# A change to a kernel

A Trainium2 kernel in raw Bass. Each change is traced through the code before it is run; then its result is given, and at the end why.

## The inputs

The reference program's inputs, by name, type and shape:

~~~text
x: float32 [128, 768]
src: int32 [2176]
dst: int32 [2176]
edge_attr_256: float32 [2176, 256]
L0_gnn_Wn: float32 [768, 768]
L0_gnn_bn: float32 [768]
L0_gnn_We: float32 [768, 256]
L0_gnn_be: float32 [768]
L0_gnn_W1: float32 [3, 768, 1536]
L0_gnn_b1: float32 [3, 768]
L0_gnn_ln_g: float32 [3, 768]
L0_gnn_ln_b: float32 [3, 768]
L0_gnn_W2: float32 [3, 768, 768]
L0_gnn_b2: float32 [3, 768]
L0_gnn_Wqkv: float32 [2304, 768]
L0_gnn_bqkv: float32 [2304]
L0_gnn_Wo: float32 [768, 768]
L0_gnn_bo: float32 [768]
L1_gnn_W: float32 [64, 64]
L1_gnn_attn_l: float32 [1, 12, 64]
L1_gnn_attn_r: float32 [1, 12, 64]
L1_gnn_W_res: float32 [64, 64]
L2_gnn_W1: float32 [768, 768]
L2_gnn_att_src1: float32 [768]
L2_gnn_att_dst1: float32 [768]
L2_gnn_b1: float32 [768]
L2_gnn_W2: float32 [768, 768]
L2_gnn_att_src2: float32 [768]
L2_gnn_att_dst2: float32 [768]
L2_gnn_b2: float32 [768]
L3_gnn_W1: float32 [768, 1024]
L3_gnn_a_src1: float32 [4, 256]
L3_gnn_a_dst1: float32 [4, 256]
L3_gnn_b1: float32 [1024]
L3_gnn_g1: float32 [1024]
L3_gnn_be1: float32 [1024]
L3_gnn_Wr1: float32 [768, 1024]
L3_gnn_br1: float32 [1024]
L3_gnn_W2: float32 [1024, 768]
L3_gnn_a_src2: float32 [1, 768]
L3_gnn_a_dst2: float32 [1, 768]
L3_gnn_b2: float32 [768]
L3_gnn_g2: float32 [768]
L3_gnn_be2: float32 [768]
L3_gnn_Wr2: float32 [1024, 768]
L3_gnn_br2: float32 [768]
~~~

## The kernel

This version passes the check below. Parts that the changes do not touch are left out, as marked.

~~~python
import concourse.bass as bass
from concourse import mybir
from contextlib import ExitStack
F32 = mybir.dt.float32
BF16 = mybir.dt.bfloat16
F32R = mybir.dt.float32r
I32 = mybir.dt.int32
ALU = mybir.AluOpType
ACT = mybir.ActivationFunctionType
AX = mybir.AxisListType
P = 128
D = 768
# ... lines 13 to 15 left out
KC = D // P
HALF = D // 2
HC = 3
LAYERS = 3
# ... lines 20 to 23 left out
K3 = D3 // P
# ... lines 25 to 27 left out
UNIT = 1536
# ... lines 29 to 31 left out
U_G1, U_R1, U_G2, U_R2, U_END = 54, 58, 62, 66, 70
# ... lines 33 to 73 left out
ROW_LEN = [sum(n for _, n in g) for g in ROWS]
ROW_COLS = [n // P for n in ROW_LEN]
ROW_AT = {}
# ... lines 77 to 81 left out
COL_BE, COL_C1B, COL_G1G, COL_G1B, COL_LNG = 0, KC, 2 * KC, 2 * KC + K3, 2 * KC + 2 * K3
COL_LNB = COL_LNG + LAYERS * KC
COL_R1B = COL_LNB + LAYERS * KC
COLS = COL_R1B + K3
ATT_AT = {"c1": (0, 2 * D), "c2": (2 * D, 2 * D), "g1": (4 * D, 2 * D3), "g2": (4 * D + 2 * D3, 2 * D)}
CONV = {"c1": 0, "c2": 1, "g1": 2, "g2": 4}
# ... lines 88 to 93 stand in the diff
    ctx = ExitStack()
    with ctx:
        def sb(name, shape, dt=F32):
            return ctx.enter_context(nc.sbuf_tensor(name, shape, dt))
        sems = {}
        def sem(name):
            if name not in sems:
                sems[name] = ctx.enter_context(nc.semaphore(name))
            return sems[name]
# ... lines 103 to 108 left out
        def rounded(at, n):
            if at < REGION * UNIT:
                return lows_r[:, at:at + n]
            return highs_r[:, at - REGION * UNIT:at - REGION * UNIT + n]
# ... lines 113 to 116 left out
        row3 = sb("row3", [P, max(ROW_LEN)], BF16)
# ... lines 118 to 120 left out
        warm = sb("warm", [P, 512], BF16)
        ident = sb("ident", [P, P])
# ... lines 123 to 138 left out
        actT = sb("actT", [P, KC, P])
        hidT, (bias_high,) = sb_under("hidT", [P, K3, P], [("bias_high", [P, D3], F32R)])
        norm, (first_high,) = sb_under("norm", [P, D3], [("first_high", [P, K3, P], F32R)])
# ... lines 142 to 151 left out
        rstd = sb("rstd", [P, 1])
# ... lines 153 to 162 left out
        deep_high, deep_low = (act_parts[:, i * D3:(i + 1) * D3].rearrange("p (k n) -> p k n", k=K3) for i in (1, 2))
# ... lines 164 to 183 left out
        q_nat, k_nat, v_nat = (part(A0 + i * D, D) for i in range(3))
# ... lines 185 to 198 left out
        bank = [ctx.enter_context(nc.psum_tensor(f"bank{i}", [P, 512], F32)) for i in range(8)]
        A, T, G = bank[0:4], bank[4:6], bank[6:8]
# ... lines 201 to 210 left out
        def _(sp):
# ... lines 212 to 218 left out
            def load_vectors(name):
                at, n = ATT_AT[name]
                sp.dma_start(att[name], att_in[:, at:at + n].partition_broadcast(P)).then_inc(sem(name + "_att_in"), 16)
# ... lines 222 to 234 left out
            at = col = 0
# ... lines 236 to 240 left out
            for j in range(REGION):
# ... lines 242 to 248 left out
                if j == 2:
# ... lines 250 to 254 left out
                    g, at = ROW_AT["ln2b"]
                    sp.dma_start(row3[ROW_BASE[g] + 3:ROW_BASE[g] + 6, ROW_AT["r2b"][1]:ROW_AT["r2b"][1] + D],
                                 scratch[:, ROW_LEN[0] + at:ROW_LEN[0] + at + D]).then_inc(sem("rows_ready"), 16)
# ... lines 258 to 292 left out
            sp.wait_ge(sem("out_proj"), 2)
# ... lines 294 to 315 left out
        def _(pool):
            pool.memset(warm[:, :], 0.0).then_inc(sem("warm"), 1)
# ... lines 318 to 332 left out
            def reciprocal_deviation(n):
                pool.wait_ge(sem("ln_var"), n + 1)
                pool.tensor_tensor(rstd[:, :], mv[:, 1:2], mhalf[:, :], ALU.pow).then_inc(sem("ln_rstd"), 1)
# ... lines 336 to 347 left out
            for u in POOL_LOWS:
                pool.wait_ge(sem("late_high"), LATE.index(u) + 1)
                pool.tensor_tensor(rounded(place(u), UNIT), ring[:, place(u):place(u) + UNIT],
# ... lines 351 to 354 left out
        @block.tensor
        def _(pe):
            def keep_warm(bank_, n):
                for _ in range(n):
                    pe.matmul(bank_[:, :], warm[:, 0:P], warm[:, :], start=True, stop=True)
            def arrived(u, j):
                pe.wait_ge(sem(f"weights{j}_in"), 16 * (u // REGION + (1 if j < PRELUDE else 0)))
            def add_row(dst, name, at, n, start=False, stop=True, open_group=False):
                g, off = ROW_AT[name]
# ... lines 364 to 375 stand in the diff
                    u = u0 + b // UNIT
                    if b % UNIT == 0 or k == ks[0]:
                        arrived(u, u % REGION)
                    if ready is not None:
                        ready(k)
                    o = place(u) + b % UNIT
                    mm = pe.matmul(bank_[:, 0:w], lhsT[:, k, :], ring[:, o:o + w],
                                   start=(k == 0), stop=(stop and k == chunks - 1))
                return mm
            def project(u0, banks, lhsT, chunks, done, row=None, at=0, more=None, w=HALF, ready=None):
                for half in range(2):
                    mm = products(u0, banks[half], lhsT, chunks, half, w, range(chunks),
                                  ready if half == 0 else None, stop=row is None)
                    if row is not None:
                        mm = add_row(banks[half], row, at + half * w, w)
                    mm.then_inc(sem(done), 1)
                    if more is not None:
                        more(half)
            def layer_unit(l, j):
# ... lines 395 to 401 stand in the diff
                    for k in ks:
                        b = (half * chunks + k) * w
                        u = u0 + b // UNIT
                        wh, wl = late_rounded(u, b % UNIT, w), place(u) + b % UNIT
                        if ready is not None:
                            ready(which, k)
                        if which == "high":
                            if (b % UNIT == 0 or k == ks[0]) and u in LATE:
                                pe.wait_ge(sem(low_signal(u)[0]), low_signal(u)[1])
# ... lines 411 to 426 stand in the diff
                    if more is not None:
                        more(half)
            def node_bias_row(half):
                pe.wait_ge(sem("bias_low"), 1)
                w = slice(half * HALF, (half + 1) * HALF)
# ... lines 432 to 434 left out
            def halves_of_actT(n):
                def ready(k):
                    if k % HC == 0:
                        pe.wait_ge(sem("actT"), n + k // HC)
                return ready
            def transposes(src, banks, done, per=HC, n=KC):
                for c in range(n):
                    mm = pe.transpose(banks[c // per][:, (c % per) * P:(c % per + 1) * P],
                                      src[:, c * P:(c + 1) * P], ident[:, :])
                    if c % per == per - 1:
                        mm.then_inc(sem(done), 1)
            def graph_sums(i):
                pe.wait_ge(sem("features_high"), i + 1)
                for k in range(EDGE_CUTS[i], EDGE_CUTS[i + 1]):
                    pe.matmul(A[2][:, 0:P + DE], dst_hot[:, k, :], src_edge[:, k, :], start=(k == 0), stop=True,
                              skip_group_check=True)
            def edge_lows(i):
                pe.wait_ge(sem("features_low"), i + 1)
                for k in range(EDGE_CUTS[i], EDGE_CUTS[i + 1]):
                    mm = pe.matmul(A[2][:, P:P + DE], dst_hot[:, k, :], features_low[:, k, :], start=False, stop=True,
                                   skip_group_check=True)
# ... lines 456 to 468 left out
            pe.wait_ge(sem("warm"), 1)
            keep_warm(A[3], W_START)
            pe.wait_ge(sem("x_in"), 16)
            pe.wait_ge(sem("ident"), 1)
# ... lines 473 to 497 left out
            pe.transpose(G[1][:, 0:P], cnt, ident[:, :]).then_inc(sem("graph_T"), 1)
            pe.transpose(G[0][:, 0:P], edge_sum[:, 0:P], ident[:, :])
            pe.transpose(G[0][:, P:2 * P], edge_sum[:, P:2 * P], ident[:, :]).then_inc(sem("graph_T"), 1)
# ... lines 501 to 530 left out
            def low_products(bank_, b0, xs, ks):
                for k in ks:
                    _, low, _, ready = xs[k]
# ... lines 534 to 538 left out
            def after(*waits):
                def ready():
# ... lines 541 to 592 left out
            late_project(U_Q, A[0:2], (act_high, act_low), "q_proj", ready=
                         lambda which, k: pe.wait_ge(sem("act_" + which), 2 * LAYERS + k // HC + 1)
                         if k % HC == 0 else None)
            project(U_K, A[2:4], actT, KC, "k_proj", "bqkv", D, ready=halves_of_actT(3))
            def head_transposes(src, banks, done):
                for h in range(H0):
                    mm = pe.transpose(banks[h // 4][0:DH, (h % 4) * P:(h % 4 + 1) * P],
                                      src[:, h * DH:(h + 1) * DH], ident[:, :])
                    if h % 4 == 3:
                        mm.then_inc(sem(done), 1)
# ... lines 603 to 608 left out
            late_project(U_V, G, (act_high, act_low), "v_proj", "bqkv", 2 * D, more=between)
            for b in range(2):
                pe.wait_ge(sem("qT"), b + 1)
                pe.wait_ge(sem("kT"), b + 1)
                for h in range(4 * b, 4 * b + 4):
                    mm = pe.matmul(A[2 + b][:, (h % 4) * P:(h % 4 + 1) * P], qT[0:DH, h, :], kT[0:DH, h, :],
# ... lines 615 to 631 stand in the diff
                    mm = pe.matmul(A[b][:, (h % 4) * DH:(h % 4 + 1) * DH], probT[:, h, :],
                                   v_nat[:, h * DH:(h + 1) * DH], start=True, stop=True)
                mm.then_inc(sem("attn_psum"), 1)
            for half in range(2):
                pe.wait_ge(sem("attended"), half + 1)
                for c in range(HC):
                    cc = half * HC + c
                    mm = pe.transpose(A[2 + half][:, c * P:(c + 1) * P], norm[:, cc * P:(cc + 1) * P],
# ... lines 640 to 663 stand in the diff
            pe.wait_ge(sem("masks"), 1)
            pe.wait_ge(sem("w_lr"), 8)
            EB = [G[0], G[1], T[0]]
            for b in range(3):
                pe.matmul(EB[b][:, :], identb[:, :], mask1[:, :, :].rearrange("p h n -> p (h n)"),
                          start=True, stop=True)
                for h in range(4 * b, 4 * b + 4):
                    o = EB[b][:, (h % 4) * P:(h % 4 + 1) * P]
                    pe.matmul(o, w_l[:, h, :], actT[:, h // 2, :], start=False, stop=True, skip_group_check=True)
                    mm = pe.matmul(o, actT[:, h // 2, :], w_r[:, h, :], start=False, stop=True,
                                   skip_group_check=True)
# ... lines 675 to 728 left out
            def convolve(u0, banks, lhsT, name):
                products(u0, banks[0], lhsT, KC, 0, HALF, range(KC), stop=True).then_inc(sem(name + "_proj"), 1)
# ... lines 731 to 733 left out
                products(u0, banks[1], lhsT, KC, 1, HALF, [KC - 1], stop=True).then_inc(sem(name + "_proj"), 1)
                pe.wait_ge(sem("conv_alphaT"), CONV[name] + 1)
            x_transposes(1)
            pe.wait_ge(sem("actT"), 8)
            terms(actT, "c1")
            convolve(U_C1, A[0:2], actT, "c1")
# ... lines 740 to 742 left out
                pe.matmul(T[c // HC][:, (c % HC) * P:(c % HC + 1) * P], h_nat[:, c * P:(c + 1) * P],
                          alphaT4[:, 0, :], start=True, stop=True).then_inc(sem("c1_agg"), 1)
# ... lines 745 to 755 stand in the diff
                        b = (c // 4 * KC + k) * 512
                        if c % 4 == 0 and b % UNIT == 0:
                            arrived(U_R1 + b // UNIT, (U_R1 + b // UNIT) % REGION)
                        o = place(U_R1 + b // UNIT) + b % UNIT + c % 4 * P
                        mm = pe.matmul(A[2 + c // 4][:, (c % 4) * P:(c % 4 + 1) * P], ring[:, o:o + P],
                                       actT[:, k, :], start=(k == 0), stop=(k == KC - 1))
                    if c % 4 == 3:
                        mm.then_inc(sem("r1_proj"), 1)
            def pair_logits(p):
                pe.matmul(G[0][:, 0:2 * P], identb[:, :], mask2[:, 0:2, :].rearrange("p h n -> p (h n)"),
                          start=True, stop=False)
                pe.wait_ge(sem("conv_diag"), CONV["g1"] + p + 1)
                pe.matmul(G[0][:, 0:2 * P], onesf[:, :], diag4[:, 2 * p:2 * p + 2, :].rearrange("p h n -> p (h n)"),
# ... lines 769 to 774 left out
            def pair_aggregate(p):
                pe.wait_ge(sem("conv_h"), CONV_H["g1"] + p + 1)
                pe.wait_ge(sem("conv_alphaT"), CONV["g1"] + p + 1)
                for h in range(2):
                    mm = pe.matmul(T[p][:, h * O3:(h + 1) * O3], alphaT4[:, 2 * p + h, :],
                                   h_nat[:, (2 * p + h) * O3:(2 * p + h + 1) * O3], start=False, stop=True,
                                   skip_group_check=True)
                mm.then_inc(sem("g1_agg"), 1)
            x_transposes(2)
            late_products(U_G1, A[0], (act_high, act_low), KC, 0, 512, stop=True, ready=lambda which, k: pe.wait_ge(
                sem("act_" + which), 2 * LAYERS + 3 + k // HC) if k % HC == 0 else None).then_inc(sem("g1_proj"), 1)
            late_products(U_G1, A[1], (act_high, act_low), KC, 1, 512, ["high"])
            pair_logits(0)
            late_products(U_G1, A[1], (act_high, act_low), KC, 1, 512, ["low"], stop=True).then_inc(sem("g1_proj"), 1)
            pe.wait_ge(sem("actT"), 10)
# ... lines 790 to 808 left out
            deep = (deep_high, deep_low)
            for half in range(2):
                late_products(U_G2, T[half], deep, K3, half, HALF, ["high"],
                              None if half else lambda which, k: pe.wait_ge(sem("g1_outT"), k + 1))
            for half in range(2):
                late_products(U_G2, T[half], deep, K3, half, HALF, ["low"], stop=True, ready=None if half else (
# ... lines 815 to 827 stand in the diff
            second_residual(0, ["high"], range(6, K3))
            second_residual(0, ["low"])
            residual_rows(0).then_inc(sem("r2_proj"), 1)
            residual_rows(1)
            alpha_transposes(G[1], 1, "g2")
            second_residual(1, ["high"], range(2))
# ... lines 834 to 839 left out
            second_residual(1, ["low"]).then_inc(sem("r2_proj"), 1)
        @block.scalar
        def _(act):
            def copy_actT(n, banks=T):
                for half in range(2):
                    act.wait_ge(sem("actT_psum"), n + half + 1)
                    act.copy(actT[:, half * HC:(half + 1) * HC, :].rearrange("p k n -> p (k n)"),
                             banks[half][:, 0:HALF]).then_inc(sem("actT"), 1)
            def high_part(l, j):
                act.wait_ge(sem(f"weights{j}_in"), 16 * l + (32 if j < PRELUDE else 16))
                u = slice(j * UNIT, (j + 1) * UNIT)
                act.copy(highs_r[:, u], ring[:, u]).then_inc(sem("weight_high"), 1)
# ... lines 852 to 858 left out
            act.copy(ones_r[:, 0:P], onesf[:, :]).then_inc(sem("ones_r"), 1)
            copy_actT(0)
            act.wait_ge(sem("node_bias_in"), 32)
            act.copy(bias_high[0:1, 0:D], node_bias).then_inc(sem("bias_high"), 1)
            def feature_high(i):
                k = slice(EDGE_CUTS[i], EDGE_CUTS[i + 1])
                act.wait_ge(sem(f"edges{i}_in"), 16)
                act.copy(src_edge[:, k, P:P + DE], features[:, k, :]).then_inc(sem("features_high"), 1)
            def copy_nodes(half):
                act.wait_ge(sem("node_proj"), half + 1)
                act.copy(nodes[:, half * HALF:(half + 1) * HALF], A[half][:, 0:HALF]).then_inc(sem("nodes"), 1)
# ... lines 870 to 888 left out
            act.copy(graph_sum[:, :], A[2][:, 0:P + DE]).then_inc(sem("edge_sum"), 1)
            high_part(0, 1)
            act.wait_ge(sem("graph_T"), 2)
            act.copy(edge_sumT.rearrange("p k n -> p (k n)"), G[0][:, 0:2 * P]).then_inc(sem("edge_sumT"), 1)
            act.wait_ge(sem("wlr_psum"), 1)
            act.copy(degB[:, :], A[3][:, 0:P]).then_inc(sem("degB"), 1)
            act.copy(wlr[:, :], A[3][:, P:P + 2 * H1]).then_inc(sem("wlr"), 1)
            def layer(l):
# ... lines 897 to 912 left out
                for dst, done in ((hid_high, "hid_high"), (hidT, "hid_full")):
                    for c in range(KC):
                        act.wait_ge(sem("hidT_psum"), KC * l + (c + 1 if c < 2 else 4 if c < 4 else 6))
                        act.activation(dst[:, c, :], chunk_bank[l][c], ACT.Relu,
                                       bias=cols[:, COL_LNB + l * KC + c:COL_LNB + l * KC + c + 1],
                                       scale=cols[:, COL_LNG + l * KC + c:COL_LNG + l * KC + c + 1]
                                       ).then_inc(sem(done), 1)
# ... lines 920 to 924 left out
            def high_copies(n, banks, dst, src_ready, done):
                for half in range(2):
                    act.wait_ge(sem(src_ready), n + half + 1)
                    act.copy(dst[:, half * HC:(half + 1) * HC, :].rearrange("p k n -> p (k n)"),
                             banks[half][:, 0:HALF]).then_inc(sem(done), 1)
# ... lines 930 to 938 left out
            for half in range(2):
                act.wait_ge(sem("k_proj"), half + 1)
                act.copy(k_nat[:, half * HALF:(half + 1) * HALF], A[2 + half][:, 0:HALF]).then_inc(sem("k_nat"), 1)
            for u in range(U_WO, U_WO + 3):
                late_high(u)
            for b in range(2):
                act.wait_ge(sem("qT_psum"), b + 1)
                act.copy(qT[0:DH, 4 * b:4 * b + 4, :].rearrange("p h n -> p (h n)"), T[b][0:DH, :]
                         ).then_inc(sem("qT"), 1)
            for b in range(2):
                act.wait_ge(sem("kT_psum"), b + 1)
                act.copy(kT[0:DH, 4 * b:4 * b + 4, :].rearrange("p h n -> p (h n)"), A[b][0:DH, :]
                         ).then_inc(sem("kT"), 1)
# ... lines 952 to 957 stand in the diff
                act.activation(pb, pb, ACT.Exp).then_inc(sem("prob"), 1)
            act.wait_ge(sem("probT_psum"), 1)
            act.copy(probT[:, 0:4, :].rearrange("p h n -> p (h n)"), T[0][:, :]).then_inc(sem("probT"), 1)
            act.wait_ge(sem("probT_psum"), 2)
            act.copy(probT[:, 4:8, :].rearrange("p h n -> p (h n)"), T[1][:, :]).then_inc(sem("probT"), 1)
            high_copies(0, A[2:4], hid_high, "attnT_psum", "attnT_high")
            for i, w in enumerate((w_l, w_r)):
                for q in range(2):
                    s = slice(q * O1, (q + 1) * O1)
                    act.copy(w[s, 1 - q:H1:2, :], warm[s, 0:P].unsqueeze(1).broadcast_to([O1, H1 // 2, P])
                             ).then_inc(sem("w_lr"), 1)
# ... lines 969 to 974 stand in the diff
                act.wait_ge(sem("b1_max"), b + 1)
                for h in range(4 * b, 4 * b + 4):
                    ins = act.activation(e12[:, h, :], e12[:, h, :], ACT.Exp, bias=small[:, 16 + h:17 + h])
                ins.then_inc(sem("b1_exp"), 1)
            def copy_ft(b):
                act.wait_ge(sem("ft_psum"), b + 1)
                act.copy(h_nat[:, b * HALF:(b + 1) * HALF], A[b][:, 0:HALF]).then_inc(sem("ft"), 1)
# ... lines 982 to 1011 left out
            def copy_h(banks, w, half, name):
                act.wait_ge(sem(name + "_proj"), half + 1)
                act.copy(h_nat[:, half * w:(half + 1) * w], banks[half][:, 0:w]).then_inc(sem("conv_h"), 1)
# ... lines 1015 to 1027 left out
                ins.then_inc(sem("conv_exp"), 1)
            def copy_alphaT(heads, name):
                act.wait_ge(sem("conv_alphaT_psum"), CONV[name] + 1)
# ... lines 1031 to 1036 stand in the diff
            exponentials(1, "c1")
            copy_alphaT(1, "c1")
            copy_h(A[0:2], HALF, 1, "c1")
# ... lines 1040 to 1044 left out
            late_high(U_R2 + 1)
            copy_h(A[0:2], HALF, 0, "c2")
            raw_logits(1, "c2")
            exponentials(1, "c2")
# ... lines 1049 to 1054 stand in the diff
            def pair_raw(p):
                act.wait_ge(sem("conv_logits"), CONV["g1"] + p + 1)
                for h in range(2):
                    ins = act.activation(e4[:, 2 * p + h, :], G[0][:, h * P:(h + 1) * P], ACT.Identity,
# ... lines 1059 to 1081 left out
            for c in range(K3):
                if c % 2 == 0:
                    act.wait_ge(sem("g1_normT_psum"), c // 2 + 1)
                act.activation(hidT[:, c, :], NB[c // 2][:, (c % 2) * P:(c % 2 + 1) * P], ACT.Relu,
# ... lines 1086 to 1091 stand in the diff
            exponentials(1, "g2")
            copy_alphaT(1, "g2")
        @block.vector
        def _(v):
            done = [0]
            def step(ins):
                done[0] = done[0] + 1
                ins.then_inc(sem("vector_step"), 1)
                v.wait_ge(sem("vector_step"), done[0])
            v.wait_ge(sem("iotas"), 2)
            v.tensor_scalar(ident[:, :], iota_i[:, 0:P], 0.0, None, ALU.is_equal).then_inc(sem("ident"), 1)
# ... lines 1103 to 1130 left out
            def half_stats(half, src, n):
                step(v.bn_stats(stats[:, 6 * half:6 * half + 6], src))
                if half == 0:
                    step(v.tensor_scalar(stats[:, 2:3], stats[:, 2:3], n * EPS, None, ALU.add))
            def row_variance(n, parts=2):
                v.bn_aggr(mv[:, :], stats[:, 0:6 * parts]).then_inc(sem("ln_var"), 1)
                v.wait_ge(sem("ln_var"), n + 1)
# ... lines 1138 to 1140 left out
            def normalise(dst, src):
                return v.tensor_scalar(dst, src, mv[:, 0:1], rstd[:, 0:1], ALU.subtract, ALU.mult)
# ... lines 1143 to 1146 left out
            def low_copies(n, banks, high, low, high_ready, done):
                for half in range(2):
                    v.wait_ge(sem(high_ready), n + half + 1)
                    v.tensor_tensor(half_of(low, half), banks[half][:, 0:HALF], half_of(high, half).bitcast(F32),
                                    ALU.subtract).then_inc(sem(done), 1)
            def add_edges(l, half):
                v.wait_ge(sem("edge_term"), half + 1)
                v.wait_ge(sem("agg_psum"), 2 * l + (half + 1))
                v.tensor_tensor(half_of(agg_full, half), spare_banks[l][half][:, 0:HALF],
                                half_of(edge_term, half), ALU.add).then_inc(sem("agg_full"), 1)
# ... lines 1157 to 1161 left out
            def edge_terms(half):
                v.wait_ge(sem("edge_proj"), half + 1)
                for c in range(half * HC, (half + 1) * HC):
                    ins = v.scalar_tensor_tensor(edge_term[:, c, :], degB[:, :], cols[:, COL_BE + c:COL_BE + c + 1],
# ... lines 1166 to 1177 left out
            v.tensor_copy(cntT[:, :], G[1][:, 0:P]).then_inc(sem("cntT"), 1)
# ... lines 1179 to 1184 left out
            def layer(l):
# ... lines 1186 to 1219 left out
                for half in range(2):
                    v.wait_ge(sem("update_proj"), 2 * l + (half + 1))
                    nh = nodes[:, half * HALF:(half + 1) * HALF]
                    v.tensor_tensor(nh, A[2 + half][:, 0:HALF], nh, ALU.add).then_inc(sem("nodes"), 1)
# ... lines 1224 to 1230 left out
            def weigh(name, u0, blocks=range(2 * KC)):
                v.wait_ge(sem(name + "_att_in"), 16)
                for b in blocks:
# ... lines 1234 to 1238 left out
                    at = place(u) + b * HALF % UNIT
# ... lines 1240 to 1249 left out
                v.tensor_tensor(watt[name][:, :, 0:DST + 1:DST].rearrange("p k i -> p i k"), wpart[:, :, 0, :],
                                wpart[:, :, 1, :], ALU.add).then_inc(sem(name + "_watt"), 1)
                v.wait_ge(sem(name + "_watt"), 1)
            low_part(LAYERS, 2)
            v.wait_ge(sem("actT"), 4)
            low_copies(2 * LAYERS, T, act_high, act_low, "act_high", "act_low")
            v.wait_ge(sem("nodes"), 2 * LAYERS + 2)
            v.tensor_tensor(x[:, :], x[:, :], nodes[:, :], ALU.add).then_inc(sem("x_sum"), 1)
            v.wait_ge(sem("x_sum"), 1)
            v.wait_ge(sem("actT_psum"), 2 * LAYERS + 4)
            def scaled_q(half):
                v.wait_ge(sem("q_proj"), half + 1)
                v.tensor_scalar(q_nat[:, half * HALF:(half + 1) * HALF], A[half][:, 0:HALF], DH ** -0.5, None,
                                ALU.mult).then_inc(sem("q_nat"), 1)
            def late_low(u):
                v.wait_ge(sem("late_high"), LATE.index(u) + 1)
# ... lines 1266 to 1278 left out
            for b in range(2):
# ... lines 1280 to 1282 left out
                v.tensor_tensor(prob[:, 4 * b:4 * b + 4, :], sc,
                                small[:, 16 + 4 * b:20 + 4 * b].unsqueeze(2).broadcast_to([P, 4, P]),
                                ALU.subtract).then_inc(sem("score_shift"), 1)
# ... lines 1286 to 1290 left out
            def edge_mask(m, edges):
                v.tensor_scalar(m[:, :, :], edges.unsqueeze(1).broadcast_to([P, 4, P]), 0.5, MASKED,
                                ALU.is_lt, ALU.mult).then_inc(sem("masks"), 1)
            for b in range(2):
                v.wait_ge(sem("attn_psum"), b + 1)
                v.tensor_tensor(norm[:, b * HALF:(b + 1) * HALF].rearrange("p (h n) -> p h n", h=4),
# ... lines 1297 to 1318 stand in the diff
            v.wait_ge(sem("blk_in"), 16)
            v.wait_ge(sem("bd_zero"), 1)
            for i in range(2):
                for q in range(2):
# ... lines 1323 to 1330 stand in the diff
                step(leaky(e12[:, 4 * b:4 * b + 4, :]))
                v.tensor_reduce(small[:, 16 + 4 * b:20 + 4 * b], e12[:, 4 * b:4 * b + 4, :], AX.X, ALU.max,
                                negate=True).then_inc(sem("b1_max"), 1)
            def head_sums(b):
                v.wait_ge(sem("b1_exp"), b + 1)
                for h in range(4 * b, 4 * b + 4):
                    v.tensor_tensor_reduce(e12[:, h, :], e12[:, h, :], cnt, 1.0, 0.0, ALU.mult, ALU.add,
# ... lines 1338 to 1353 left out
            for b in range(3):
                s = slice(b * QUAD, (b + 1) * QUAD)
                if b == 0:
                    v.wait_ge(sem("b1_recip"), 1)
                    v.wait_ge(sem("b1_agg"), 1)
                    step(v.tensor_tensor(norm[:, s].rearrange("p (h n) -> p h n", h=4),
                                         head_sum[b][:, 0:QUAD].rearrange("p (h n) -> p h n", h=4),
                                         small[:, 32:36].unsqueeze(2).broadcast_to([P, 4, O1]), ALU.mult))
                else:
                    v.wait_ge(sem("b1_scaled"), b)
                step(v.tensor_tensor(norm[:, s], A[2 + b // 2][:, b % 2 * QUAD:(b % 2 + 1) * QUAD], norm[:, s], ALU.add))
# ... lines 1365 to 1374 stand in the diff
                          under_logits=None):
                if name in watt:
                    v.wait_ge(sem("rows_one"), 2)
                    v.wait_ge(sem("conv_terms"), TERMS[name])
                    step(v.tensor_copy(pair_r[0:1, :], G[1][0:1, 0:P]))
                    ins = v.tensor_copy(pair_l[DST:DST + 1, :], G[1][DST:DST + 1, 0:P])
                elif heads == 1:
                    ins = v.tensor_scalar(diag4[:, 0, :], ident[:, :], small[:, 0:1], None, ALU.mult)
                else:
                    ins = v.tensor_tensor(diag4[:, :, :], ident[:, :].unsqueeze(1).broadcast_to([P, heads, P]),
# ... lines 1385 to 1403 left out
                    ins.then_inc(sem("vector_step"), 1)
                v.wait_ge(sem("vector_step"), done[0])
# ... lines 1406 to 1411 left out
            def terms_of(heads, name, w, halves=range(2)):
                v.wait_ge(sem(name + "_att_in"), 16)
                o = 2 * w // heads if heads > 1 else w
                for half in halves:
                    v.wait_ge(sem("conv_h"), CONV_H[name] + half + 1)
                    for i in range(2):
                        for h in range(w // o):
                            at = half * (w // o) + h
# ... lines 1420 to 1431 left out
            for c in range(HC):
                cc = HC + c
                v.wait_ge(sem("c1_agg"), KC)
                v.tensor_scalar(hidT[:, cc, :], T[1][:, c * P:(c + 1) * P],
                                cols[:, COL_C1B + cc:COL_C1B + cc + 1], 0.0, ALU.add, ALU.max
# ... lines 1437 to 1444 stand in the diff
            def pair_diagonals(p):
                h = 2 * p
                v.tensor_tensor(diag4[:, h:h + 2, :], ident[:, :].unsqueeze(1).broadcast_to([P, 2, P]),
                                small[:, h:h + 2].unsqueeze(2).broadcast_to([P, 2, P]), ALU.mult
# ... lines 1449 to 1455 left out
            def pair_alpha(p):
# ... lines 1457 to 1461 left out
                    ins.then_inc(sem("vector_step"), 1)
                v.wait_ge(sem("vector_step"), done[0])
# ... lines 1464 to 1484 left out
            for half in range(2):
                normalise(norm[:, half * 512:(half + 1) * 512], T[half][:, :]).then_inc(sem("g1_norm"), 1)
# ... lines 1487 to 1494 left out
            for half in range(2):
                for c in range(4 * half, 4 * half + 4):
                    ins = deep_sum(norm[:, c * P:(c + 1) * P], c)
                step(ins)
                v.wait_ge(sem("g1_outT"), 4 * half + 4)
                v.tensor_tensor(deep_low[:, 4 * half:4 * half + 4, :].rearrange("p k n -> p (k n)"),
                                norm[:, half * 512:(half + 1) * 512],
                                deep_high[:, 4 * half:4 * half + 4, :].rearrange("p k n -> p (k n)").bitcast(F32),
                                ALU.subtract).then_inc(sem("deep_low"), 1)
# ... lines 1504 to 1511 stand in the diff
            row_variance(LAYERS + 4)
            v.wait_ge(sem("gain2_in"), 16)
            for half in range(2):
                s = slice(half * HALF, (half + 1) * HALF)
                ins = v.scalar_tensor_tensor(norm[:, s], A[half][:, 0:HALF], mv[:, 0:1], gain2[:, s],
                                             ALU.subtract, ALU.mult)
            step(ins)
# ... lines 1519 to 1528 stand in the diff
                s = slice(half * HALF, (half + 1) * HALF)
                normalise(norm[:, s], x[:, s]).then_inc(sem("out_ready"), 1)
def _np_inputs(inputs):
# ... lines 1532 to 1551 left out
    row = {"bn": "L0_gnn_bn", "b1": "L0_gnn_b1", "b2": "L0_gnn_b2", "bo": "L0_gnn_bo", "c2b": "L2_gnn_b2",
# ... lines 1553 to 1579 left out
~~~

## The check

Each version is built for the chip and then run in the instruction-level simulator with its race detector on. The run must end, and the outputs must be finite and agree with the reference within bounds. A version can fail by a data race, a semaphore race, a deadlock, NaN or inf, wrong values, a read of memory that it has not written, or a refusal by the build. The simulator fills memory that was never written with NaN and refuses most reads of bytes that still belong to an earlier tile.

## Change 1, to the kernel above

~~~diff
--- before.py
+++ after.py
@@ -88,6 +88,7 @@
 CONV_H = {"c1": 0, "c2": 2, "g1": 4, "g2": 6}
 W_START, W_WEIGHTS, W_EDGES, W_COUNTS, W_NORM, W_PROB, W_BLOCK, W_COPY, W_B1 = 6, 3, 3, 2, 10, 4, 12, 2, 6
 DST = 32
+PIECE_AT = [0, 3, 5]
 TERMS = {"c1": 1, "c2": 2}
 GAIN2_AT = 6 * D + 2 * D3
 def gnn_kernel(nc, x_in, src_in, dst_in, edge_in, stream_in, cols_in, rows_in, blk_in, blka_in, att_in, out):
@@ -364,12 +365,12 @@
                 b = ROW_BASE[g]
                 return pe.matmul(dst[:, 0:n], ones3[b:b + 3, :], row3[b:b + 3, bass.ds(at + off, n)],
                                  start=start, stop=stop, skip_group_check=open_group)
-            def add_residual(bank_, half):
-                return pe.matmul(bank_[:, 0:HALF], ident[:, :], x[:, half * HALF:(half + 1) * HALF],
-                                 start=False, stop=False)
             def first_rows(banks, name, at, w, stop=False):
                 for half in range(2):
                     add_row(banks[half], name, at + half * w, w, start=True, stop=stop)
+            def rows_onto(banks, name):
+                for half in range(2):
+                    add_row(banks[half], name, half * HALF, HALF, stop=True, open_group=True)
             def products(u0, bank_, lhsT, chunks, half, w, ks, ready=None, stop=False):
                 for k in ks:
                     b = (half * chunks + k) * w
@@ -395,7 +396,7 @@
                 name, value = layer_low(l, j)
                 pe.wait_ge(sem(name), value)
             def late_products(u0, bank_, parts_, chunks, half, w, passes=("high", "low"), ready=None, ks=None,
-                              stop=False, after_rows=False):
+                              stop=False, after_rows=False, laid=False):
                 high, low = parts_
                 ks = range(chunks) if ks is None else ks
                 for which in passes:
@@ -411,16 +412,17 @@
                             elif b % UNIT == 0 or k == ks[0]:
                                 layer_unit(LAYERS, u % REGION)
                             pe.matmul(bank_[:, 0:w], high[:, k, :], wh,
-                                      start=(k == 0 and not after_rows), stop=False)
-                            mm = pe.matmul(bank_[:, 0:w], high[:, k, :], rounded(wl, w), start=False, stop=False)
+                                      start=(k == 0 and not after_rows), stop=laid, skip_group_check=laid)
+                            mm = pe.matmul(bank_[:, 0:w], high[:, k, :], rounded(wl, w), start=False, stop=laid,
+                                           skip_group_check=laid)
                         else:
                             mm = pe.matmul(bank_[:, 0:w], low[:, k, :], wh, start=False,
-                                           stop=(stop and k == chunks - 1))
+                                           stop=(stop and k == chunks - 1) or laid, skip_group_check=laid)
                 return mm
-            def late_project(u0, banks, parts_, done, row=None, at=0, ready=None, more=None):
+            def late_project(u0, banks, parts_, done, row=None, at=0, ready=None, more=None, laid=False):
                 for half in range(2):
                     mm = late_products(u0, banks[half], parts_, KC, half, HALF, ready=ready if half == 0 else None,
-                                       stop=row is None, after_rows=row is None)
+                                       stop=row is None, after_rows=row is None, laid=laid)
                     if row is not None:
                         mm = add_row(banks[half], row, at + half * HALF, HALF)
                     mm.then_inc(sem(done), 1)
@@ -615,17 +617,16 @@
                                    start=True, stop=True)
                 mm.then_inc(sem("scores"), 1)
             pe.wait_ge(sem("v_nat"), 2)
-            pe.wait_ge(sem("x_sum"), 1)
             for b in range(2):
-                if b == 0:
-                    keep_warm(A[0], W_PROB - 1)
-                add_row(G[b], "bo", b * HALF, HALF, start=True, stop=False)
-                add_residual(G[b], b)
+                keep_warm(A[0], 2 * W_PROB if b == 0 else 0)
                 pe.wait_ge(sem("prob"), b + 1)
                 for h in range(4 * b, 4 * b + 4):
                     mm = pe.transpose(T[b][:, (h % 4) * P:(h % 4 + 1) * P], prob[:, h, :], ident[:, :])
                 mm.then_inc(sem("probT_psum"), 1)
-            pe.wait_ge(sem("score_shift"), 2)
+                if b == 0:
+                    pe.wait_ge(sem("score_shift"), 2)
+                    pe.wait_ge(sem("x_laid"), 2)
+                    rows_onto(G, "bo")
             for b in range(2):
                 pe.wait_ge(sem("probT"), b + 1)
                 for h in range(4 * b, 4 * b + 4):
@@ -640,24 +641,21 @@
                                       ident[:, :])
                 mm.then_inc(sem("attnT_psum"), 1)
             late_project(U_WO, G, (hid_high, hid_low), "out_proj", ready=
-                         lambda which, k: pe.wait_ge(sem("attnT_" + which), k // HC + 1) if k % HC == 0 else None)
+                         lambda which, k: pe.wait_ge(sem("attnT_" + which), k // HC + 1) if k % HC == 0 else None,
+                         laid=True)
             def x_transposes(n):
                 banks = G if n == 2 else T
                 if n == 2:
                     first_rows(T, "g1b", 0, 512, stop=True)
                 keep_warm(A[0], W_BLOCK + (0, 5, -3)[n])
                 for half in range(2):
-                    pe.wait_ge(sem("x_ready"), 2 * n + half + 1)
                     for c in range(HC):
+                        if half * HC + c in PIECE_AT:
+                            pe.wait_ge(sem("x_ready"), 3 * n + PIECE_AT.index(half * HC + c) + 1)
                         cc = half * HC + c
                         mm = pe.transpose(banks[half][:, c * P:(c + 1) * P], x[:, cc * P:(cc + 1) * P], ident[:, :])
                     mm.then_inc(sem("actT_psum"), 1)
-                if n == 1:
-                    for half in range(2):
-                        add_row(A[2 + half], "c2b", half * HALF, HALF, start=True, stop=False)
-                    add_residual(A[3], 1)
-                else:
-                    keep_warm(A[0], W_COPY)
+                keep_warm(A[0], W_COPY)
             x_transposes(0)
             pe.wait_ge(sem("actT"), 6)
             pe.wait_ge(sem("bd"), 4)
@@ -745,11 +743,13 @@
             def c1_out(k):
                 pe.wait_ge(sem("c1_outT_a" if k < HC else "c1_outT_b"), k % HC + 1)
             terms(hidT, "c2", c1_out)
+            pe.wait_ge(sem("x_laid"), 4)
+            rows_onto(A[2:4], "c2b")
             convolve(U_C2, A[0:2], hidT, "c2")
             for half in range(2):
                 pe.wait_ge(sem("conv_h"), CONV_H["c2"] + half + 1)
                 pe.matmul(A[2 + half][:, 0:HALF], alphaT4[:, 0, :], h_nat[:, half * HALF:(half + 1) * HALF],
-                          start=False, stop=True).then_inc(sem("c2_agg"), 1)
+                          start=False, stop=True, skip_group_check=True).then_inc(sem("c2_agg"), 1)
             def residual(cs):
                 for c in cs:
                     for k in range(KC):
@@ -815,13 +815,15 @@
                     lambda which, k: pe.wait_ge(sem("deep_low"), k // 4 + 1) if k % 4 == 0 else None)
                               ).then_inc(sem("g2_proj"), 1)
             def second_residual(half, passes, ks=range(K3)):
-                return late_products(U_R2, A[2 + half], deep, K3, half, HALF, passes, ks=ks, after_rows=half == 1,
-                                     stop=half == 1)
+                return late_products(U_R2, A[2 + half], deep, K3, half, HALF, passes, ks=ks, after_rows=True,
+                                     laid=True)
             def residual_rows(half):
                 g, at = ROW_AT["r2b"]
                 b = ROW_BASE[g]
                 return pe.matmul(A[2 + half][:, 0:HALF], ones3[b:b + 6, :],
-                                 row3[b:b + 6, at + half * HALF:at + (half + 1) * HALF], start=half == 1, stop=half == 0)
+                                 row3[b:b + 6, at + half * HALF:at + (half + 1) * HALF], start=False, stop=True,
+                                 skip_group_check=True)
+            pe.wait_ge(sem("x_laid"), 6)
             second_residual(0, ["high"], range(6))
             first_rows(A[0:2], "g2b", 0, HALF)
             logits(G[0], 1, "g2")
@@ -952,6 +954,16 @@
             for half in range(2):
                 act.wait_ge(sem("v_proj"), half + 1)
                 act.copy(v_nat[:, half * HALF:(half + 1) * HALF], G[half][:, 0:HALF]).then_inc(sem("v_nat"), 1)
+            def lay_x(banks):
+                for half in range(2):
+                    act.copy(banks[half][:, 0:HALF], x[:, half * HALF:(half + 1) * HALF]).then_inc(sem("x_laid"), 1)
+            def summed_x(banks, name, n):
+                for half in range(2):
+                    act.wait_ge(sem(name), half + 1)
+                    act.copy(x[:, half * HALF:(half + 1) * HALF], banks[half][:, 0:HALF]).then_inc(sem("x_summed"), 1)
+            act.wait_ge(sem("x_sum"), 1)
+            act.wait_ge(sem("v_nat"), 2)
+            lay_x(G)
             for b in range(2):
                 act.wait_ge(sem("score_shift"), b + 1)
                 pb = prob[:, 4 * b:4 * b + 4, :].rearrange("p h n -> p (h n)")
@@ -969,6 +981,8 @@
                     act.copy(w[s, q:H1:2, :],
                              wlr[s, i * H1 + q:(i + 1) * H1:2].unsqueeze(2).broadcast_to([O1, H1 // 2, P])
                              ).then_inc(sem("w_lr"), 1)
+            act.wait_ge(sem("x_laid"), 2)
+            summed_x(G, "out_proj", 0)
             copy_actT(2 * LAYERS + 4)
             EB = [G[0], G[1], T[0]]
             def head_exponentials(b):
@@ -1031,6 +1045,8 @@
                 act.copy(alphaT4[:, 0:heads, :].rearrange("p h n -> p (h n)"), G[1][:, 0:heads * P]
                          ).then_inc(sem("conv_alphaT"), 1)
             copy_actT(2 * LAYERS + 6)
+            act.wait_ge(sem("x_ready"), 6)
+            lay_x(A[2:4])
             late_high(U_G1 + 2)
             copy_h(A[0:2], HALF, 0, "c1")
             raw_logits(1, "c1")
@@ -1049,6 +1065,8 @@
             late_high(U_R2 + 2)
             copy_alphaT(1, "c2")
             copy_h(A[0:2], HALF, 1, "c2")
+            act.wait_ge(sem("x_laid"), 4)
+            summed_x(A[2:4], "c2_agg", 1)
             late_high(U_R2 + 3)
             high_copies(2 * LAYERS + 8, G, act_high, "actT_psum", "act_high")
             copy_actT(2 * LAYERS + 8, G)
@@ -1086,6 +1104,8 @@
                                bias=cols[:, COL_G1B + c:COL_G1B + c + 1],
                                scale=cols[:, COL_G1G + c:COL_G1G + c + 1]).then_inc(sem("g1_relu"), 1)
             late_high(U_R2)
+            act.wait_ge(sem("deep_low"), 2)
+            lay_x(A[2:4])
             copy_h(T, HALF, 0, "g2")
             copy_h(T, HALF, 1, "g2")
             raw_logits(1, "g2")
@@ -1297,22 +1317,18 @@
                                 A[b][:, 0:HALF].rearrange("p (h n) -> p h n", h=4),
                                 small[:, 32 + 4 * b:36 + 4 * b].unsqueeze(2).broadcast_to([P, 4, DH]),
                                 ALU.mult).then_inc(sem("attended"), 1)
+            def normalised_pieces():
+                for a, b in zip(PIECE_AT, PIECE_AT[1:] + [KC]):
+                    normalise(x[:, a * P:b * P], x[:, a * P:b * P]).then_inc(sem("x_ready"), 1)
             def block_end(banks, name, n, summed, weighed_between=()):
                 for half in range(2):
                     v.wait_ge(sem(name), half + 1)
-                    s = slice(half * HALF, (half + 1) * HALF)
-                    if half in summed:
-                        half_stats(half, banks[half][:, 0:HALF], D)
-                    else:
-                        step(v.tensor_tensor(x[:, s], banks[half][:, 0:HALF], x[:, s], ALU.add))
-                        half_stats(half, x[:, s], D)
+                    half_stats(half, banks[half][:, 0:HALF], D)
                     if half == 0 and weighed_between:
                         weigh("c2", U_C2, weighed_between)
                 row_stats(n)
-                for half in range(2):
-                    s = slice(half * HALF, (half + 1) * HALF)
-                    normalise(x[:, s], banks[half][:, 0:HALF] if half in summed else x[:, s]
-                              ).then_inc(sem("x_ready"), 1)
+                v.wait_ge(sem("x_summed"), summed)
+                normalised_pieces()
             v.tensor_copy(identb[:, :], ident[:, :]).then_inc(sem("identb"), 1)
             edge_mask(mask1, cnt)
             low_copies(0, A[2:4], hid_high, hid_low, "attnT_high", "attnT_low")
@@ -1323,8 +1339,8 @@
                     v.tensor_copy(bd[q * O1:(q + 1) * O1, i * P + q * O1:i * P + (q + 1) * O1],
                                   blk[q * O1:(q + 1) * O1, i * O1:(i + 1) * O1]).then_inc(sem("bd"), 1)
             weigh("c2", U_C2, range(1))
-            block_end(G, "out_proj", LAYERS, range(2), range(1, 3))
-            v.wait_ge(sem("x_ready"), 2)
+            block_end(G, "out_proj", LAYERS, 2, range(1, 3))
+            v.wait_ge(sem("x_ready"), 3)
             weigh("c2", U_C2, range(3, 7))
             def head_maximum(b):
                 v.wait_ge(sem("b1_raw"), b + 1)
@@ -1365,10 +1381,8 @@
                 step(v.scalar_tensor_tensor(x[:, s], norm[:, s], 0.0, x[:, s], ALU.max, ALU.add))
                 half_stats(b, x[:, s], D)
             row_stats(LAYERS + 1, 3)
-            for half in range(2):
-                s = slice(half * HALF, (half + 1) * HALF)
-                normalise(x[:, s], x[:, s]).then_inc(sem("x_ready"), 1)
-            v.wait_ge(sem("x_ready"), 4)
+            normalised_pieces()
+            v.wait_ge(sem("x_ready"), 6)
             late_low(U_G1)
             late_low(U_G1 + 1)
             def attention(heads, name, guard, in_logits=(), in_exponentials=(), weighed_in_logits=(),
@@ -1437,8 +1451,8 @@
                                 ).then_inc(sem("c1_outT_b"), 1)
             attention(1, "c2", False, in_logits=(U_G1 + 3, U_R2 + 1))
             late_low(U_R2 + 2)
-            block_end(A[2:4], "c2_agg", LAYERS + 2, [1])
-            v.wait_ge(sem("x_ready"), 6)
+            block_end(A[2:4], "c2_agg", LAYERS + 2, 4)
+            v.wait_ge(sem("x_ready"), 9)
             v.wait_ge(sem("actT"), 10)
             low_copies(2 * LAYERS + 2, G, act_high, act_low, "act_high", "act_low")
             late_low(U_R2 + 3)
@@ -1504,8 +1518,6 @@
             late_low(U_R2)
             terms_of(1, "g2", HALF)
             attention(1, "g2", True)
-            v.wait_ge(sem("r2_proj"), 1)
-            step(v.tensor_tensor(x[:, 0:HALF], A[2][:, 0:HALF], x[:, 0:HALF], ALU.add))
             for half in range(2):
                 v.wait_ge(sem("g2_agg"), half + 1)
                 half_stats(half, A[half][:, 0:HALF], D)
@@ -1519,10 +1531,9 @@
             v.wait_ge(sem("ln_rstd"), LAYERS + 5)
             for half in range(2):
                 s = slice(half * HALF, (half + 1) * HALF)
-                step(v.scalar_tensor_tensor(x[:, s], norm[:, s], rstd[:, 0:1], x[:, s], ALU.mult, ALU.add))
-                if half == 1:
-                    v.wait_ge(sem("r2_proj"), 2)
-                    step(v.tensor_tensor(x[:, s], A[3][:, 0:HALF], x[:, s], ALU.add))
+                v.wait_ge(sem("r2_proj"), half + 1)
+                step(v.scalar_tensor_tensor(x[:, s], norm[:, s], rstd[:, 0:1], A[2 + half][:, 0:HALF],
+                                            ALU.mult, ALU.add))
                 half_stats(half, x[:, s], D)
             row_stats(LAYERS + 5)
             for half in range(2):
~~~

### Trace

1. The hunks, in order.
- `PIECE_AT = [0, 3, 5]`: normalised pieces of x, in chunks of 128 columns.
- `add_residual` removed; `rows_onto` added (start=False rows onto two banks).
- `late_products` and `late_project`: new `laid`, which sets stop and `skip_group_check`.
- Attention: "bo" rows and the identity product of x leave G; `rows_onto(G, "bo")` comes after waits on `score_shift` 2 and `x_laid` 2. The `x_sum` wait leaves PE.
- `out_proj` uses laid=True; `x_transposes` waits on `x_ready` at 3 per call; the "c2b" rows leave it.
- c2: wait `x_laid` 4, rows onto A[2:4], aggregate start=False.
- `second_residual`: never starts; wait `x_laid` 6.
- ScalarE: `lay_x` (x into banks) three times; `summed_x` (banks into x) twice.
- VectorE: `block_end` takes statistics from PSUM, waits on `x_summed`, normalises x in three pieces. The final sum reads A[2 + half].

2. Are the new counts right? Pieces are chunks 0-2, 3-4 and 5, so each `normalised_pieces` gives 3 increments: 3, 6, 9. PE for n=0 waits on 1 at chunk 0, 2 at chunk 3 and 3 at chunk 5; n=1 gives 4, 5, 6; n=2 gives 7, 8, 9. VectorE waits on 3, 6, 9 and ScalarE on 6. `x_laid` rises to 2, 4, 6, and PE waits on those values. `x_summed` rises to 2 then 4, matching `summed` 2 and 4. These counts close.

3. Can the attention part lock up? ScalarE lays G after `x_sum` 1 and `v_nat` 2, before its `score_shift` waits. VectorE gives `score_shift` from scores that PE issued earlier. PE issues the first transposes after `prob` 1, then waits on `score_shift` 2 and `x_laid` 2. ScalarE needs nothing from `rows_onto` for `prob`. No cycle shows in the printed lines.

4. Do PE's start=False rows add to x in G? The last writer was `late_project(U_V, G, ..., "bqkv", ...)`: row is given, so `after_rows` is False and k=0 starts. That clears the bank's bits and sets columns 0:384; the rest accumulates. ScalarE's copy leaves bits alone, as the Trainium skill's PSUM page states. `rows_onto` then adds to x on 0:384, and out_proj adds too. G closes. The copy is fp32, a legal PSUM write.

5. Who reads G after out_proj? PE does `mm.then_inc(sem(done), 1)` per half. ScalarE now runs `act.wait_ge(sem(name), half + 1)` and copies `banks[half][:, 0:HALF]` into x. VectorE runs `v.wait_ge(sem(name), half + 1)` and `half_stats(half, banks[half][:, 0:HALF], D)`, whose `bn_stats` reads the same bank. With half=0 both are released by `out_proj` = 1 and read G[0], columns 0:384, all 128 partitions. With half=1 both are released by 2 and read G[1].

6. Does anything order these reads? VectorE's `v.wait_ge(sem("x_summed"), summed)` stands after both `half_stats` and `row_stats`, too late. ScalarE's `summed_x` waits only on `x_laid` 2, its own increment, and on out_proj. `weigh` in between involves VectorE and an attention load. No printed wait puts either read before the other.

7. Is read against read harmless? They write nothing to the bank, so no bytes are in doubt. The Trainium skill's PSUM page says otherwise about the bank: two engines in one bank and quadrant collide, ScalarE-read with VectorE-read included, and colliding readers mostly get wrong data. The working kernel's own lines separate such pairs: `v.wait_ge(sem("actT"), 10)` stands before `low_copies(2 * LAYERS + 2, G, ...)`, although the lows need only `act_high`; that wait lets ScalarE's second read of G finish. `v.wait_ge(sem("actT"), 4)` does the same for T. The suspicion stands: a PSUM bank conflict on G[0] and G[1].

8. The same pair recurs at c2: `summed_x(A[2:4], "c2_agg", 1)` and `block_end(A[2:4], "c2_agg", LAYERS + 2, 4)` both open on `c2_agg` half + 1. Nothing printed orders them either.

9. Are x's own bytes ordered? `lay_x` reads x on ScalarE, then `summed_x` writes it after a wait on `x_laid`. `normalised_pieces` follows `x_summed`. The c2 write to x follows `actT` activity fed by PE's transposes of x. The SBUF side closes.

10. Do bits hold for the third lay, into A[2:4]? The printed residual writes `A[2 + c // 4][:, (c % 4) * P:...]` with start=(k == 0). At c=3, k=0 that clears bits across the 2 KiB bank and sets only 384:512; c=7 does so in A[3]. ScalarE then copies x into 0:384 after `deep_low` 2, and `second_residual` has `after_rows=True`, so its k=0 matmul never starts. With bits clear on 0:384 the first matmul after the copy overwrites x, and only later terms accumulate. By the page's rule the sum then lacks x, and `scalar_tensor_tensor(x[:, s], norm..., A[2 + half]...)` yields wrong values. Lines 790 to 808 are left out and could contain another write to A[2:4].

11. For c2, the visible b1 result in A[3] covers 0:256 while x is laid on 0:384. The writing lines are left out, so the bits on 0:384 cannot be settled.

12. Is the final sum's operand legal? It has one PSUM tensor, A[2 + half], beside norm in SBUF, with `rstd` as pointer scalar. `r2_proj` half + 1 precedes it. It closes.

13. Weighing. The unordered ScalarE and VectorE reads of G come first, right after out_proj, and no schedule gives them an order. The lost x in A[2:4] comes near the end and would appear as wrong values if the early pair were tolerated. The forecast is a PSUM bank conflict reported as a data race, with wrong values the runner-up.

Verdict before the run: it fails with a data race (chance of passing: 13 in 100).

### Result

The version failed with a data race.

~~~text
PsumBankConflict: PSUM bank conflict (core 0): Activation READ(bank6) and the earlier DVE READ(bank6) both use PSUM bank 6, partitions 0-31, and nothing orders them: the earlier instruction is DVE instruction #180 and engine Activation is only synchronized with DVE instructions through #171.
Prior Instruction I-2459 : DVE BNStats wait:S[out_proj]>=1 out=[dt.float32@stats_set:[[18, 128], [1, 6]]] in=[dt.float32@bank6_set:[[512, 128], [1, 384]]]  update:S[vector_step]++1
Current Instruction I-1965 : ACT TensorCopy wait:S[out_proj]>=1 out=[dt.float32@x_set:[[768, 128], [1, 384]]] in=[dt.float32@bank6_set:[[512, 128], [1, 384]]]  update:S[x_summed]++1
~~~

## Trying a fix

Steps 5 to 8 found it: `BNStats` and ScalarE's `TensorCopy` both read bank6 on `out_proj` 1, DVE #180 against known #171. VectorE must wait for each `x_summed` half, also for `c2_agg`. Steps 10 and 11 found bits likely clear under A[2:4]; zero matmuls before both lays set them.

~~~diff
--- before.py
+++ after.py
@@ -656,4 +656,7 @@
                         mm = pe.transpose(banks[half][:, c * P:(c + 1) * P], x[:, cc * P:(cc + 1) * P], ident[:, :])
                     mm.then_inc(sem("actT_psum"), 1)
+                    if n == 1 and half == 0:
+                        keep_warm(A[2], 1)
+                        keep_warm(A[3], 1)
                 keep_warm(A[0], W_COPY)
             x_transposes(0)
@@ -812,4 +815,7 @@
                               None if half else lambda which, k: pe.wait_ge(sem("g1_outT"), k + 1))
             for half in range(2):
+                if half == 1:
+                    keep_warm(A[2], 1)
+                    keep_warm(A[3], 1)
                 late_products(U_G2, T[half], deep, K3, half, HALF, ["low"], stop=True, ready=None if half else (
                     lambda which, k: pe.wait_ge(sem("deep_low"), k // 4 + 1) if k % 4 == 0 else None)
@@ -1106,4 +1112,5 @@
             late_high(U_R2)
             act.wait_ge(sem("deep_low"), 2)
+            act.wait_ge(sem("g2_proj"), 2)
             lay_x(A[2:4])
             copy_h(T, HALF, 0, "g2")
@@ -1324,4 +1331,5 @@
                 for half in range(2):
                     v.wait_ge(sem(name), half + 1)
+                    v.wait_ge(sem("x_summed"), summed - 1 + half)
                     half_stats(half, banks[half][:, 0:HALF], D)
                     if half == 0 and weighed_between:
~~~

The new waits are 1 and 2 for G, 3 and 4 for A[2:4], so each VectorE read follows ScalarE's read of that bank. The opening matmuls precede the second `actT_psum` increment and `g2_proj` 2, which ScalarE awaits before laying x. No new wait closes a cycle in the printed lines. The risk is a left-out reader of A[2:4] or another unordered access that the first message hid; the count arithmetic itself looks sound. Chance of passing: 72 in 100.

The patched version passed the check.

The run passed: `summed - 1 + half` style waits of 1 and 2, then 3 and 4, order both pairs of reads. That cures the fault, but each half's statistics now wait for ScalarE's copy. The keep_warm hunks were not tested alone, the third lay also waits for `g2_proj` 2, and no chip run was made. The try says "Steps 10 and 11 found bits likely clear": step 11 left them unsettled, so that hunk guesses at left-out lines.

## Why change 1 failed

The rule is from the PSUM page of the Trainium skill: two engines in one bank and quadrant must be ordered, even read against read. Before the change VectorE alone took the out_proj sum out of G in the printed lines, so one producer semaphore was enough.

For the laid x a second rule of that page counts: ScalarE's write sets no bit, so a matmul without start overwrites where the bit is clear. No run showed that fault.

On a chip overlapping reads could give wrong results: the page measured `PSUM_COLLISION` and mostly wrong data. This kernel on a chip was not run.

The trace in hindsight. Steps 5 to 7 decided it, and they hold. Step 8's c2 pair is likely the same fault; no run shows it alone, and the patched version orders that pair too. Step 10's lost x was not shown by a run and rests partly on left-out lines. The patched version settles it either way: whole-bank matmuls on A[2] and A[3] now set the bits of all 512 columns before the third lay, after the residual's starts at c=3 and c=7 if, as is likely, its calls stand in the left-out lines before them. The same pair of matmuls before the c2 lay covers the columns that step 11 left open. The pass does not tell whether either was needed.

To carry over. When a change lets a second engine read a PSUM bank, check that something orders it against the first engine's accesses to the same bank and quadrant, since one producer semaphore that releases both does not order them against each other.
